# A change to a kernel

A Trainium2 kernel in raw Bass. Each change is traced through the code before it is run; then its result is given, and at the end why.

## The inputs

From the reference program:

~~~python
kernel_name = 'mk_flamingo_gated_d1_seqx_r4_4389c5'
~~~

The reference program's inputs, by name, type and shape:

~~~text
x: float32 [8, 256, 256]
ctx_1024: float32 [8, 256, 256]
mask_BxS2_bf1: bool [8, 256]
mask_BxSxS2_bf1: bool [8, 256, 256]
g_xattn: float32 [1]
g_ffn: float32 [1]
L0_xattn_Wq: float32 [256, 256]
L0_xattn_Wk: float32 [256, 256]
L0_xattn_Wv: float32 [256, 256]
L0_xattn_Wo: float32 [256, 256]
L0_xattn_bo: float32 [256]
L0_ffn_clip_x: float32 [1]
L0_ffn_clip_down: float32 [1]
L0_ffn_w_gate: float32 [704, 256]
L0_ffn_w_up: float32 [704, 256]
L0_ffn_w_down: float32 [256, 704]
~~~

## The kernel

This version passes the check below. Parts that the changes do not touch are left out, as marked.

~~~python
from contextlib import ExitStack
import concourse.bass as bass
from concourse import mybir
P = 128
ALU = mybir.AluOpType
ACT = mybir.ActivationFunctionType
AX = mybir.AxisListType
F32 = mybir.dt.float32
BF16 = mybir.dt.bfloat16
U8 = mybir.dt.uint8
MAGIC = 12582912.0
QMAX = 127.0
MASKED = 1e30
EPS = 1e-5
class Chain:
    def __init__(self, engine, sem):
        self.engine, self.sem, self.base, self.n = engine, sem, 0, 0
# ... lines 18 to 26 left out
    def loop(self, i, per_iteration):
        self.before = self.base + self.n
        self.per = per_iteration
        self.base, self.n = self.before + i * per_iteration, 0
    def end(self, iterations):
        assert self.n == self.per, (self.n, self.per)
        self.base, self.n = self.before + iterations * self.per, 0
def flamingo_block(nc, x, ctx_in, mask_rows, mask_full, g_xattn, g_ffn, Wq, Wk, Wv, Wo, bo,
                   clip_x, clip_down, w_gate, w_up, w_down, out):
    B, S, E = x.shape
    I = w_gate.shape[0]
    H = 16
    D = E // H
    EC = E // P
    QC = S // P
    NT = B * QC
    T = B * S
    IC = -(-I // P)
    ILAST = I - (IC - 1) * P
    GROUPS = H // 4
    TERM_GROUPS = ((0, 3, 0), (3, 2, 1), (5, 1, 2))
    HI, MID, LO = (0, 2), (1, 1), (2, 0)
    KR = 6 * D
    KM = KR + 2
    HH = H // 2
    NB = S // 32
    NCH = 4
    CW = T // NCH
# ... lines 55 to 69 stand in the diff
    scratch = nc.dram_tensor("qk_parts", (B, 10, E, S), BF16).ap()
    x_dram = x.rearrange("b (c p) e -> p (b c) e", p=P)
    ctx_dram = ctx_in.rearrange("b (c p) e -> p (b c) e", p=P)
    out_dram = out.rearrange("b (c p) e -> p (b c) e", p=P)
    with ExitStack() as stack:
        def sb(name, shape, dt=F32):
            return stack.enter_context(nc.sbuf_tensor(name, shape, dt))
        def pb(name, shape, dt=F32):
            return stack.enter_context(nc.psum_tensor(name, shape, dt))
        def sem(name):
            return stack.enter_context(nc.semaphore(name))
        x_rows = sb("x_rows", [P, NT, E])
        w_t = sb("w_t", [P, 4, EC, E])
        v_all = sb("v_all", [P, NT, E])
        v_cur = sb("v_cur", [P, 2, QC, H, 2 * D])
        mask_u8 = sb("mask_u8", [P, NT, S], U8)
        mask_bias = sb("mask_bias", [P, NT, S], BF16)
        wgu_rows = sb("wgu_rows", [P, 2, IC, E])
        wd_rows = sb("wd_rows", [P, EC, I])
        wgu_b = sb("wgu_b", [P, 2, IC, E], BF16)
        wd_b = sb("wd_b", [P, EC, I], BF16)
        wgu_t = sb("wgu_t", [P, 2, EC, IC * P], BF16)
        wd_t = sb("wd_t", [P, IC, E], BF16)
        ident_f = sb("ident_f", [P, P])
        ident_b = sb("ident_b", [P, P], BF16)
        ones_f = sb("ones_f", [P, P])
        tg_bo = sb("tg_bo", [P, E])
        wd_scale = sb("wd_scale", [P, E])
        wd_diag = sb("wd_diag", [P, EC, P])
        neg_max = sb("neg_max", [P, 2, QC, H])
        max_f = sb("max_f", [HH, 2, S])
        max_parts = sb("max_parts", [HH, 2, 2, S], BF16)
# ... lines 102 to 120 left out
        gate_x = sb("gate_x", [P, NT])
# ... lines 122 to 127 left out
        words = 2 * H * S // 2
        q_st = big[:, 0:words].bitcast(BF16).rearrange("p (a h s) -> p a h s", a=2, h=H)
        k_st = big[:, words:2 * words].bitcast(BF16).rearrange("p (a h s) -> p a h s", a=2, h=H)
        ctx_rows = big[:, 2 * words:2 * words + 2 * QC * E].rearrange("p (a c e) -> p a c e", a=2, c=QC)
        qk_st = big[:, 0:2 * words].bitcast(BF16).rearrange("p (w a h s) -> p w a h s", w=2, a=2, h=H)
        p_first = big[:, 2 * words:2 * words + HH * QC * S].rearrange("p (h c s) -> p h c s", h=HH, c=QC)
# ... lines 134 to 136 left out
        def part(size, first=False):
            used[0] = size if first else used[0] + size
            assert used[0] <= 8192
            return arena[:, used[0] - size:used[0]]
        w_rows = part(4 * EC * E, True).rearrange("p (w c e) -> p w c e", w=4, c=EC)
        xn = part(2 * QC * E).rearrange("p (a c e) -> p a c e", a=2, c=QC)
        xn_t = part(2 * EC * S).rearrange("p (a n) -> p a n", a=2)
        ctx_t = part(2 * EC * S).rearrange("p (a n) -> p a n", a=2)
        parts = part(2 * 2 * 3 * EC * S // 2).bitcast(BF16).rearrange("p (a w k n) -> p a w k n", a=2, w=2, k=3)
        resid = sb("resid", [P, 2, 2, EC * S])
        turned = part(2 * S, True).rearrange("p (g j r) -> p g j r", g=2, j=NB)
        att = part(S).rearrange("p (j g d) -> p j g d", j=NB, g=2)
        att_t = part(2 * EC * S).rearrange("p (a c s) -> p a c s", a=2, c=EC)
        out_scaled = part(QC * E).rearrange("p (c e) -> p c e", c=QC)
        p_second = part(HH * QC * S).rearrange("p (h c s) -> p h c s", h=HH, c=QC)
        xq = part(2 * CT * E, True).rearrange("p (a t e) -> p a t e", a=2, t=CT)
        xq_b = part(CT * E // 2).bitcast(BF16).rearrange("p (t e) -> p t e", t=CT)
# ... lines 154 to 159 left out
        bank_a = pb("bank_a", [P, 3, 512])
        bank_b = pb("bank_b", [P, 4, 512])
        bank_o = pb("bank_o", [P, 512])
        bank_m = bank_a[:, 2]
        spare = (bank_o, bank_m)
# ... lines 165 to 188 left out
        a_done, max_done = sem("a_done"), sem("max_done")
        mt_done, mf_done, mp_done = sem("mt_done"), sem("mf_done"), sem("mp_done")
        s_done, exp_done = sem("s_done"), sem("exp_done")
        v_ready = sem("v_ready")
        pv_done, turn_done = sem("pv_done"), sem("turn_done")
        at_done = sem("at_done")
        wo_done, x_res_ready, x2_done = sem("wo_done"), sem("x_res_ready"), sem("x2_done")
        out_scaled_done = sem("out_scaled_done")
        means_done, hat_done = sem("means_done"), sem("hat_done")
        row_done = sem("row_done")
        rs2_ready, amax_part, amax_spread, scale_ready = (
            sem("rs2_ready"), sem("amax_part"), sem("amax_spread"), sem("scale_ready"))
        poison_sum, x_over_scale, last_hat = sem("poison_sum"), sem("x_over_scale"), sem("last_hat")
        xq_ready, xq_tr, xq_t_ready = sem("xq_ready"), sem("xq_tr"), sem("xq_t_ready")
        pool_h_done, up_copied, pool_x = sem("pool_h_done"), sem("up_copied"), sem("pool_x")
        gate_done, up_done, silu_done, h_done = sem("gate_done"), sem("up_done"), sem("silu_done"), sem("h_done")
        pad_zero, h_scale_ready = sem("pad_zero"), sem("h_scale_ready")
        y_rounded, y_free, hq_ready = sem("y_rounded"), sem("y_free"), sem("hq_ready")
        down_done, y_scaled, x2_stored = sem("down_done"), sem("y_scaled"), sem("x2_stored")
        out_last, summed, row_sum, stored_act = sem("out_last"), sem("summed"), sem("row_sum"), sem("stored_act")
        dve_chain, pool_chain = sem("dve_chain"), sem("pool_chain")
        G, CLIP, TG, EXPC, SIG = (scal[:, n:n + 2] for n in (0, 2, 4, 6, 8))
        AMAX, S_X, INV_X, HMAX, S_H, INV_H, OUT_S, PSUM_, PALL, TMP, TMP2 = (scal[:, n:n + 1] for n in range(10, 21))
        block = stack.enter_context(nc.Block())
        def tiles(b):
            return slice(QC * b, QC * b + QC) if isinstance(b, int) else bass.ds(b * QC, QC)
        def tile(t):
# ... lines 216 to 240 stand in the diff
        def w_load(queue, n, w):
            queue.dma_start(w_rows[:, n], w.rearrange("(c p) e -> p c e", p=P)).then_inc(w_in[n], 16)
        def ctx_load(queue, b):
            if b >= 2:
                queue.wait_ge(ct_done, b - 1)
            queue.dma_start(ctx_rows[:, b % 2], ctx_dram[:, tiles(b)]).then_inc(c_in[b % 2], 16)
        def product_free(n, c):
            if c in POOL_CHUNKS:
                return pool_h_done, 2 * n + (c // 3 + 1)
            return h_done, 4 * n + (DVE_CHUNKS.index(c) + 1)
        def hats(n):
            return v_all[:, n * CT:(n + 1) * CT].rearrange("p t e -> p (t e)")
        def alone(engine):
            engine.sem_inc(carrier, 1)
        def pairs(engine, first, last, step):
            with engine.Fori(0, (last - first + 1) // 2) as i:
                step(i * 2 + first, first % 2, i)
                step(i * 2 + (first + 1), 1 - first % 2, i)
        @block.sync
        def _(sp):
            def x_load(b):
                if b >= 2:
                    sp.wait_ge(x_in[b % 2], 16 * (b // 2))
                sp.dma_start(x_rows[:, tiles(b)], x_dram[:, tiles(b)]).then_inc(x_in[b % 2], 16)
            for p in range(2):
                sp.sem_inc(parts_out[p], 16)
            x_load(0)
# ... lines 268 to 287 left out
            def stack_load(b, p, quarter):
                h = slice(4 * quarter, 4 * quarter + 4)
                for at, n, k in TERM_GROUPS:
                    pair = scratch[tile(b), 0:2 * (3 + k)].rearrange("a (w k) (d h) s -> (a k d) w h s", w=2, h=H)
                    sp.dma_start(qk_st[at * D:(at + n) * D, :, p, h], pair[0:n * D, :, h]
                                 ).then_inc(stack_in[p][quarter], 16)
            def max_rows(b, p, half):
                sp.wait_ge(mp_done, 2 * b + half + 1)
                for k in range(2):
                    sp.dma_start(q_st[KR + k:KR + k + 1, p, HH * half:HH * half + HH],
                                 max_parts[:, half, k]).then_inc(max_in[half], 16)
            for b in range(B):
# ... lines 300 to 308 left out
                if 2 <= b <= 5:
                    first, half = divmod(b - 2, 2)
                    sp.wait_ge(parts_out[first], 32)
                    stack_load(first, first, 2 * half)
                    stack_load(first, first, 2 * half + 1)
            for p in range(2):
                sp.wait_ge(parts_out[p], 16 + 16 * B // 2)
            def step(b, p, i=None, ahead=True, after=True):
                max_rows(b, p, 1)
                for quarter in range(4):
                    if quarter == 2 and ahead:
                        max_rows(b + 1, 1 - p, 0)
                    if after:
                        sp.wait_ge(s_done, H * b + 4 * quarter + 4)
# ... lines 323 to 327 left out
            step(7, 1, ahead=False, after=False)
# ... lines 329 to 341 left out
        def _(pool):
# ... lines 343 to 394 left out
            def v_copy(b, p):
                alone(pool)
                pool.tensor_copy(v_cur[:, p, :, :, 0:D],
                                 v_all[:, tiles(b)].rearrange("p c (h d) -> p c h d", h=H)).then_inc(v_ready, 1)
            def max_split(b, half):
                pool.wait_ge(mf_done, 2 * b + half + 1)
                alone(pool)
                chain.step(pool.tensor_copy(max_parts[:, half, 0], max_f[:, half]))
                pool.tensor_tensor(max_parts[:, half, 1], max_f[:, half], max_parts[:, half, 0],
                                   ALU.subtract).then_inc(mp_done, 1)
            def second_rstd(b, p):
                pool.wait_ge(means_done, b + 1)
                alone(pool)
                rstd(newton[:, 2], mv2_now[:, p, :, 1], newton[:, 0], newton[:, 1], rs2[:, tiles(b)]).then_inc(rs2_ready, 1)
            def hat(b, p):
                pool.wait_ge(v_ready, b + 1)
                pool.wait_ge(rs2_ready, b + 2)
                for c in range(QC):
                    t = tile(b * QC + c)
                    done = pool.tensor_scalar(v_all[:, t].squeeze(1), x_rows[:, t].squeeze(1), mv2_now[:, p, c, 0:1],
                                              rs2[:, t], ALU.subtract, ALU.mult)
                done.then_inc(hat_done, 1)
            def residual(b, c):
                pool.wait_ge(x_res_ready, b + 1)
                pool.wait_ge(out_scaled_done, QC * b + c + 1)
                t = tile(b * QC + c)
                pool.tensor_tensor(x_rows[:, t].squeeze(1), x_rows[:, t].squeeze(1), out_scaled[:, c], ALU.add
                                   ).then_inc(x2_done, 1)
            def add_bias(b):
                pool.tensor_tensor(x_rows[:, tiles(b)], x_rows[:, tiles(b)],
                                   tg_bo[:].unsqueeze(1).to_broadcast([P, QC, E]), ALU.add
                                   ).then_inc(x_res_ready, 1)
            def step(b, p):
                if b:
                    pool.wait_ge(max_in[1], 32 * b)
                max_split(b, 1)
                add_bias(b)
# ... lines 432 to 437 stand in the diff
                max_split(b + 1, 0)
                if b:
# ... lines 440 to 447 stand in the diff
            pool.wait_ge(consts, 1)
            v_copy(0, 0)
            lo_parts(6, 0)
            max_split(0, 0)
            lo_parts(7, 1)
            pool.wait_ge(tg_ready, 1)
            pool.wait_ge(v_stored, B + 1)
            for b in range(B - 1):
                step(b, b % 2)
# ... lines 457 to 462 stand in the diff
            second_rstd(B - 3, 1)
            hat(B - 3, 1)
            second_rstd(B - 2, 0)
            hat(B - 2, 0)
            second_rstd(B - 1, 1)
            pool.wait_ge(rs2_ready, B + 1)
            pool.wait_ge(pv_done, GROUPS * B)
            pool.memset(h_all[ILAST:P, IC - 1], 0.0).then_inc(pad_zero, 1)
            pool.wait_ge(pad_zero, 2)
            def over_scale(n):
                pool.tensor_scalar(xq[:, n % 2].rearrange("p t e -> p (t e)"), hats(n), INV_X, MAGIC, ALU.mult, ALU.add
                                   ).then_inc(pool_x, 1)
            pool.wait_ge(scale_ready, 1)
            pool.wait_ge(last_hat, 1)
            pool.wait_ge(xq_ready, 1)
            over_scale(2)
            for n in range(NCH):
                for m, c in enumerate(POOL_CHUNKS):
                    pool.wait_ge(silu_done, n * IC + c + 4)
                    pool.wait_ge(up_copied, 2 * n + m + 1)
                    pool.tensor_tensor(h_all[:, c, n * CW:(n + 1) * CW], up_scaled[:], silu[:, 1], ALU.mult
                                       ).then_inc(pool_h_done, 1)
                    if n == 0 and m == 0:
                        pool.wait_ge(xq_ready, 2)
                        over_scale(3)
            pool.wait_ge(x2_stored, 16 * ONTO)
            for b in range(ONTO):
# ... lines 490 to 496 left out
        def _(act):
# ... lines 498 to 502 left out
            def weight_copy(n):
                act.wait_ge(w_tr, n + 1)
                src = spare[n % 2][:].rearrange("p (c f) -> p c f", c=EC)
                if n < 2:
                    for c in range(EC):
                        done = act.activation(w_t[:, n, c].rearrange("p (d h) -> p d h", d=D),
                                              src[:, c].rearrange("p (h d) -> p d h", d=D), ACT.Copy)
                else:
                    done = act.activation(w_t[:, n], src, ACT.Copy)
                done.then_inc(w_ready, 1)
            def xt_copy(b, p):
                act.wait_ge(xt_done, b + 1)
                act.activation(xn_t[:, p], bank_b[:, p], ACT.Copy).then_inc(xn_t_ready, 1)
            def project(b, p, j, ahead=True, pieces=(0, 0, 0), middle=None):
                for w, done in enumerate((q_done, k_done)):
                    act.wait_ge(done, b + 1)
                    if w == 0:
                        act.wait_ge(parts_out[p], 16 * j + 16)
                    act.activation(parts[:, p, w, HI[w]], bank_a[:, w], ACT.Copy).then_inc(hi_done, 1)
                    if w == 0:
                        if middle:
                            middle()
                        round_weights(pieces[0], pieces[1])
                for w in range(2):
                    act.wait_ge(res_done, 2 * b + w + 3)
                    act.activation(parts[:, p, w, MID[w]], resid[:, p, w], ACT.Copy).then_inc(mid_done, 1)
                    if w == 0:
                        act.wait_ge(v_done, b + 1)
                        act.activation(v_all[:, tiles(b)], bank_o[:].rearrange("p (c e) -> p c e", c=QC), ACT.Copy
                                       ).then_inc(v_stored, 1)
                if ahead:
                    xt_copy(b + 2, p)
                round_weights(pieces[1], pieces[2])
            for n in range(2):
                weight_copy(n)
            xt_copy(0, 0)
            weight_copy(2)
            xt_copy(1, 1)
            act.wait_ge(consts, 3)
            def max_copy(b, half, start=False):
# ... lines 543 to 549 stand in the diff
            weight_pieces += [(wd_rows[:, c], 2 * IC + c, P) for c in range(EC)]
            def round_weights(first, last):
                if last > first:
                    act.wait_ge(w_scaled, 1)
                for rows, n, r in weight_pieces[first:last]:
                    act.activation(rows, rows, ACT.Identity, scale=w_inv[0:r, n:n + 1], bias=magic[0:r]
                                   ).then_inc(w_rounded, 1)
            def mask_biases(b):
                act.wait_ge(mask_in, 16)
                t = bass.ds(b * (2 * QC), 2 * QC)
                act.activation(mask_bias[:, t], mask_u8[:, t], ACT.Identity, scale=MASKED, bias=minus_masked[:]
                               ).then_inc(mask_ready, 1)
            def project_and_mask(b, p, j):
                project(b, p, j)
                mask_biases(b)
            pairs(act, 0, 3, project_and_mask)
            act.wait_ge(small_in, 80)
            act.activation(TG, G, ACT.Tanh).then_inc(tanhs, 1)
            act.activation(EXPC, CLIP, ACT.Exp, scale=-1.0).then_inc(tanhs, 1)
            project(4, 0, 2)
            act.wait_ge(ffn_w_in, 80)
            project(5, 1, 2, pieces=(0, 1, 2))
            weight_copy(3)
            project(6, 0, 3, ahead=False, pieces=(2, 3, 5))
            project(7, 1, 3, ahead=False, pieces=(5, 6, 8), middle=lambda: max_copy(0, 0, True))
            def exp(b, h):
# ... lines 576 to 589 stand in the diff
                bank = bank_b[:, n % 2].bitcast(BF16)
                if n < 6:
                    g, c = n // 3, 2 * (n % 3)
                    w = min(2 * P, I - c * P)
                    act.activation(wgu_t[:, g, :, c * P:c * P + w],
                                   bank[:, 0:2 * EC * P].rearrange("p (k f) -> p k f", k=EC)[:, :, 0:w],
                                   ACT.Copy).then_inc(wq_ready, 1)
                elif n < 9:
                    c = 2 * (n - 6)
                    w = 2 if n < 8 else 1
                    act.activation(wd_t[:, c:c + w], bank[:, 0:w * E].rearrange("p (c e) -> p c e", c=w),
# ... lines 601 to 620 stand in the diff
                        ffn_weights(h - HH - 1)
            for b in range(7):
                step(b, b % 2)
            step(7, 1, ahead=False)
            act.wait_ge(gate_ready, 1)
            for n in range(7, 10):
                ffn_weights(n)
            act.activation(scal[:, 21:22], magic[:], ACT.Silu)
            act.wait_ge(rs2_ready, B + 1)
            act.wait_ge(row_done, B)
            for c in range(QC):
                t = (B - 1) * QC + c
                done = act.activation(v_all[:, t], v_all[:, t], ACT.Copy, scale=rs2[:, t:t + 1])
            done.then_inc(last_hat, 1)
            act.wait_ge(scale_ready, 1)
            def xq_copy(n):
                act.wait_ge(xq_tr, n + 1)
                act.activation(xq_t[:, :, bass.ds(n * CW, CW)],
                               bank_m[:].bitcast(BF16).rearrange("p (k t) -> p k t", k=EC), ACT.Copy
                               ).then_inc(xq_t_ready, 1)
            def silus(n, copy=True):
                for c in range(IC):
                    u = n * IC + c
                    r = P if c < IC - 1 else ILAST
                    act.wait_ge(gate_done, u + 1)
                    act.wait_ge(*product_free(n, c))
                    act.activation(silu[0:r, c % 3], bank_b[0:r, c % 3], ACT.Silu,
                                   scale=w_scale_x[0:r, c:c + 1]).then_inc(silu_done, 1)
                    if c in POOL_CHUNKS:
                        act.wait_ge(up_done, u + 1)
                        act.activation(up_scaled[:], bank_a[:, 0], ACT.Copy, scale=w_scale_x[:, IC + c:IC + c + 1]
# ... lines 652 to 654 left out
            act.activation(xq[:, 1].rearrange("p t e -> p (t e)"), hats(1), ACT.Identity, scale=INV_X, bias=magic[:]
# ... lines 656 to 661 left out
            with act.Fori(0, NCH) as n:
                for q in range(CT):
                    t = n * CT + q
                    act.wait_ge(y_free, t + 1)
                    act.activation(h_round[:, q], h_all[:, :, bass.ds(t * P, P)], ACT.Identity,
                                   scale=INV_H, bias=magic[:]).then_inc(y_rounded, 1)
# ... lines 668 to 671 left out
        def _(dve):
# ... lines 673 to 698 left out
            def maxima(b, p, h, bank):
                dve.wait_ge(a_done, H * b + h + 1)
                dve.tensor_reduce(neg_max[:, p, :, h], bank.rearrange("p (c s) -> p c s", c=QC),
                                  axis=AX.X, op=ALU.max, negate=True).then_inc(max_done, 1)
            def project(b, p, j, xs=True, st=True):
# ... lines 704 to 707 left out
                for w in range(2):
                    dve.wait_ge(hi_done, 2 * b + w + 1)
                    dve.tensor_tensor(resid[:, p, w], bank_a[:, w], parts[:, p, w, HI[w]], ALU.subtract
# ... lines 711 to 747 left out
            chain.step(dve.tensor_tensor(poison[:], mask_sum[:], bank_m[:, 0:NT], ALU.min))
            dve.tensor_copy(full_rows[:], bank_m[:, NT:NT + 1]).then_inc(full_ready, 1)
# ... lines 750 to 756 left out
            dve.tensor_scalar(gate_x[:], poison[:], TG[:, 0:1], None, ALU.add).then_inc(gate_ready, 1)
# ... lines 758 to 761 left out
            def project_and_maxima(b, p, first):
                for w in range(2):
# ... lines 764 to 766 left out
                    dve.tensor_tensor(resid[:, p, w], bank_a[:, w], parts[:, p, w, HI[w]], ALU.subtract
# ... lines 768 to 772 left out
            def turn(b, pair, g=slice(0, 2)):
                dve.wait_ge(pv_done, GROUPS * b + 2 * pair + g.stop)
                done = dve.transpose(turned[:, g].rearrange("p g j r -> p (g j r)"), bank_o[:, g.start * S:g.stop * S])
# ... lines 776 to 784 left out
            def back(b, p, pair):
                chain.wait()
                if pair == 0 and not (isinstance(b, int) and b < 2):
                    dve.wait_ge(wo_done, QC * (b - 1))
                dve.transpose(att_t[:, p, pair], att[:].rearrange("p j g d -> p (j g d)")).then_inc(at_done, 1)
            def residual(b):
                dve.wait_ge(x_res_ready, b + 1)
                for c in range(QC):
                    t = b * QC + c
                    dve.wait_ge(wo_done, QC * b + c + 1)
                    dve.scalar_tensor_tensor(x_rows[:, t], bank_b[:, 2 + c, 0:E], gate_x[:, t:t + 1],
                                             x_rows[:, t], ALU.mult, ALU.add).then_inc(x2_done, 1)
# ... lines 797 to 800 left out
            def row_means(b, p):
                chain.wait()
                if not (isinstance(b, int) and b == 0):
# ... lines 804 to 821 left out
            def whole_weights(u):
# ... lines 823 to 829 left out
                if u == 3:
                    chain.wait()
                    for whole, _ in ranges:
# ... lines 833 to 839 left out
            def other(what, b, p):
                if what[0] == "row_max":
                    row_maxima(b)
                elif what[0] == "means":
                    row_means(b, p)
                elif what[0] == "stats":
                    row_stats(b, what[1])
                elif what[0] == "turn":
                    turn(b, what[1])
                elif what[0] == "rec":
                    reciprocals(b, what[1])
                elif what[0] == "scale":
                    scale_heads()
                else:
                    back(b, p, what[1])
            def step(b, p, known=B):
                for h in range(H):
                    for what, of, q in at_head(DVE_AT, h, b, p, known):
                        other(what, of, q)
                    maxima(b + 1, 1 - p, h, bank_b[:, h % 4])
            def last_step(b, p):
                weights_at = {1: 0, 3: 1, 7: 2, 8: 3, 15: 4}
                for h in range(H):
                    for what, of, q in at_head(DVE_AT, h, b, p):
                        other(what, of, q)
# ... lines 865 to 882 left out
            residual(7)
# ... lines 884 to 889 left out
            chain.step(dve.tensor_reduce(PALL, bank_o[:, E:E + P], axis=AX.X, op=ALU.add))
            chain.then(dve.tensor_tensor(SIG[:, 0:1], SIG[:, 0:1], PALL, ALU.add))
            dve.tensor_copy(wd_scale[:], bank_o[:, 0:E]).then_inc(wd_scale_ready, 1)
# ... lines 893 to 898 left out
            chain.step(dve.tensor_reduce(AMAX, bank_m[:, 0:P], axis=AX.X, op=ALU.max))
# ... lines 900 to 902 left out
            def quantise(n, a):
                dve.wait_ge(xq_tr, n)
                if isinstance(n, int):
# ... lines 906 to 918 left out
            up_banks = (bank_b[:, 3], bank_a[:, 0], bank_a[:, 1])
            dve.wait_ge(pad_zero, 2)
            def h_maximum(n, c):
# ... lines 922 to 924 left out
                else:
                    dve.wait_ge(h_done, 4 * n + DVE_CHUNKS.index(c) + 3)
                chain.then(dve.tensor_reduce(h_max[0:r, tile(u)], h_all[0:r, c, bass.ds(n * CW, CW)], axis=AX.X, op=ALU.max,
                                             apply_absolute_value=True))
            def products(n, ahead=False):
                for c, maxima_of in zip(DVE_CHUNKS, ((), (0,), (2, 1), (3,))):
# ... lines 931 to 938 left out
                    if ahead and c == 3:
                        quantise(n + 2, n)
                    if ahead and c == IC - 1:
# ... lines 942 to 944 left out
            with dve.Fori(0, 2) as n:
                chain.loop(n, IC + 1)
                products(n, ahead=True)
# ... lines 948 to 953 left out
            chain.step(dve.tensor_reduce(HMAX, bank_m[:, 0:P], axis=AX.X, op=ALU.max))
# ... lines 955 to 976 left out
            def scale_down(b):
# ... lines 978 to 980 left out
                dve.tensor_tensor(v_all[:, tiles(b)], bank_b[:, b % 4].rearrange("p (c e) -> p c e", c=QC),
                                  wd_scale[:].unsqueeze(1).to_broadcast([P, QC, E]), ALU.mult
# ... lines 983 to 993 left out
        def _(pe):
            mm, tr = nc.tensor.matmul, nc.tensor.transpose
            pe.wait_ge(idents, 4)
            def weight_tr(n):
# ... lines 998 to 1002 left out
                for k in range(EC):
                    for f in range(EC):
                        done = tr(spare[n % 2][:, k * E + f * P:k * E + (f + 1) * P],
                                  rows[:, f, k * P:(k + 1) * P], ident_f[:])
                done.then_inc(w_tr, 1)
            def x_tr(b, p, j):
                pe.wait_ge(xn_ready, b + 1)
                for k in range(EC):
                    for c in range(QC):
                        done = tr(bank_b[:, p, k * S + c * P:k * S + (c + 1) * P],
# ... lines 1013 to 1015 left out
                for k in range(EC):
                    for c in range(QC):
                        done = tr(bank_b[:, 2 + p, k * S + c * P:k * S + (c + 1) * P],
                                  ctx_rows[:, p, c, k * P:(k + 1) * P], ident_f[:])
                done.then_inc(ct_done, 1)
            def max_tr(b, p, half, to, used):
                if used:
                    pe.wait_ge(*used)
                pe.wait_ge(max_done, H * b + HH * (half + 1))
                for c in range(QC):
                    done = tr(to[0:HH, c * P:(c + 1) * P], neg_max[:, p, c, HH * half:HH * (half + 1)], ident_f[:])
                done.then_inc(mt_done, 1)
            def early_scores(h, masked):
# ... lines 1029 to 1037 left out
                for c in range(QC):
                    to = bank_b[:, h % 4, c * S:(c + 1) * S]
                    done = mm(to, q_st[0:KR, 0, h, c * P:(c + 1) * P], k_st[0:KR, 0, h], start=True, stop=not masked)
                    if masked:
                        done = mm(to, ident_b[:], mask_bias[:, c], start=False, stop=True)
                done.then_inc(a_done, 1)
            def project(b, p, j, ahead=True, between=None):
                for w, (src, ready, done) in enumerate(((xn_t, xn_t_ready, q_done), (ctx_t, ctx_t_ready, k_done))):
                    pe.wait_ge(ready, b + 1)
                    pe.wait_ge(res_done, 2 * b + w + 1)
                    for f in range(EC):
                        for k in range(EC):
                            last = mm(bank_a[:, w, f * S:(f + 1) * S], w_t[:, w, k, f * P:(f + 1) * P],
                                      src[:, p, k * S:(k + 1) * S], start=(k == 0), stop=(k == EC - 1))
# ... lines 1052 to 1056 left out
                for c in range(QC):
                    for k in range(EC):
                        last = mm(bank_o[:, c * E:(c + 1) * E], ctx_t[:, p, k * S + c * P:k * S + (c + 1) * P],
# ... lines 1060 to 1064 left out
                if ahead:
# ... lines 1066 to 1079 left out
            tr(bank_m[:, 0:NT], pad_f[:], ident_f[0:NT, 0:NT])
            mm(bank_m[:, NT:NT + 1], ones_f[:], mask_all[:], start=True, stop=True).then_inc(full_counted, 1)
            project(5, 1, 2)
            def project_and_scores(b, p, j, first, masked):
                def scores(n):
                    early_scores(first + n, masked)
                    if first and n == 1:
                        max_tr(0, 0, 0, bank_m, (w_ready, 4))
                project(b, p, j, ahead=False, between=scores)
                for n in range(6, HH):
                    scores(n)
            def ffn_weights(n):
                if n == 0:
                    pe.wait_ge(w_whole, 1)
                    pe.wait_ge(max_done, B * H)
                bank = bank_b[:, n % 2].bitcast(BF16)
                if n >= 2:
                    pe.wait_ge(wq_ready, n - 1)
                if n < 6:
                    g = n // 3
                    for k in range(EC):
                        for a in range(2):
                            c = 2 * (n % 3) + a
                            r = P if c < IC - 1 else ILAST
                            done = tr(bank[:, (2 * k + a) * P:(2 * k + a) * P + r],
                                      wgu_b[0:r, g, c, k * P:(k + 1) * P], ident_b[0:r, 0:r])
                else:
                    cs = ((0, 1), (2, 3), (4,), (5,))[n - 6]
                    for a, c in enumerate(cs):
                        r = P if c < IC - 1 else ILAST
                        for f in range(EC):
                            done = tr(bank[0:r, a * E + f * P:a * E + (f + 1) * P],
                                      wd_b[:, f, c * P:c * P + r], ident_b[:])
                done.then_inc(wq_tr, 1)
            def attend(masked):
                def scores_for_max(b, p, j, h):
                    if h % 4 == 0:
                        pe.wait_ge(stack_in[p][h // 4], 48 * j + 48)
                    pe.wait_ge(max_done, H * b + h - 3)
                    for c in range(QC):
                        to = bank_b[:, h % 4, c * S:(c + 1) * S]
                        done = mm(to, q_st[0:KR, p, h, c * P:(c + 1) * P], k_st[0:KR, p, h], start=True,
                                  stop=not masked)
                        if masked:
                            done = mm(to, ident_b[:], mask_bias[:, tile(b * QC + c)].squeeze(1), start=False, stop=True)
                    done.then_inc(a_done, 1)
                def scores_for_exp(b, p, h, known):
                    if h % HH == 0:
                        pe.wait_ge(max_in[h // HH], 32 * b + 32)
                    used = ring_free(b, ("exp", h), known)
# ... lines 1130 to 1136 stand in the diff
                            done = mm(to[:, c * P:(c + 1) * P],
                                      mask_bias[:, tile(b * QC + c), k * P:(k + 1) * P].squeeze(1), ident_b[:],
                                      start=False, stop=(c == QC - 1))
                    done.then_inc(s_done, 1)
                def product_with_v(b, p, g, start=False):
                    if g == 0:
                        pe.wait_ge(v_ready, b + 1)
                    pe.wait_ge(exp_done, H * b + 4 * g + 4)
                    if g % 2 == 0 and not start:
                        pe.wait_ge(turn_done, 2 * b + g // 2)
                    for k in range(QC):
                        for n in range(4):
                            h = 4 * g + n
                            done = mm(bank_o[n * 2 * D:(n + 1) * 2 * D, g % 2 * S:(g % 2 + 1) * S], v_cur[:, p, k, h],
                                      probabilities(h)[:, k], start=(k == 0), stop=(k == QC - 1))
                    done.then_inc(pv_done, 1)
                def project_out(b, p, c, to, used):
                    if used:
                        pe.wait_ge(*used)
                    pe.wait_ge(at_done, 2 * b + 2)
                    for f in range(EC):
# ... lines 1158 to 1172 stand in the diff
                    for h in range(H):
                        scores_for_exp(b, p, h, known)
                        if h + AHEAD < H:
                            if ahead:
# ... lines 1177 to 1184 stand in the diff
                            ffn_weights(h - HH - 1)
                project_and_scores(6, 0, 3, 0, masked)
                project_and_scores(7, 1, 3, HH, masked)
                pe.wait_ge(ones_rows, 1)
                pe.wait_ge(res_done, 2 * B + 2)
                pe.wait_ge(v_stored, B + 1)
                for h in range(AHEAD):
                    scores_for_max(1, 1, 0, h)
                step(0, 0, 0, 0)
                step(1, 1, 0, 1)
                with pe.Fori(0, 2) as i:
                    step(i * 2 + 2, 0, i + 1)
                    step(i * 2 + 3, 1, i + 1)
                step(6, 0, 3, 6, after=False)
                step(7, 1, 3, 7, ahead=False, after=False)
                pe.wait_ge(turn_done, 2 * B)
                product_with_v(7, 1, 3)
                for n in range(7, 10):
                    ffn_weights(n)
                for c in range(QC):
                    project_out(7, 1, c, bank_b[:, 2 + c], None)
            pe.wait_ge(full_ready, 1)
            weight_tr(3)
            full = pe.value_load(full_rows[0:1, 0:1], min_val=0, max_val=P * S)
            with pe.If(full == P * S):
                attend(False)
            with pe.Else():
                attend(True)
            pe.wait_ge(x2_done, QC * B)
            def spread(to, column):
                return tr(to, column.to_broadcast([P, P]), ident_f[:])
            pe.wait_ge(diag_ready, 1)
            pe.wait_ge(poison_sum, 1)
            mm(bank_o[:, 0:E], ones_f[:], wd_diag[:].rearrange("p c e -> p (c e)"), start=True, stop=True)
            spread(bank_o[:, E:E + P], PSUM_).then_inc(diag_done, 1)
            pe.wait_ge(wq_ready, 10)
            pe.wait_ge(amax_part, 1)
            spread(bank_m[:, 0:P], TMP).then_inc(amax_spread, 1)
            pe.wait_ge(wd_scale_ready, 1)
            def xq_transpose(n):
                pe.wait_ge(xq_ready, n + 1)
                bank = bank_m[:].bitcast(BF16)
                for k in range(EC):
                    for t in range(CT):
                        done = tr(bank[:, k * CW + t * P:k * CW + (t + 1) * P], xq_b[:, t, k * P:(k + 1) * P],
# ... lines 1230 to 1232 left out
            up_banks = (bank_b[:, 3], bank_a[:, 0], bank_a[:, 1])
            def gate_up(n, ahead=True):
                pe.wait_ge(xq_t_ready, n + 1)
                for c in range(IC):
                    r, u = (P if c < IC - 1 else ILAST), n * IC + c
                    for g, (to, free, done) in enumerate((
# ... lines 1239 to 1242 left out
                        for k in range(EC):
                            last = mm(to, wgu_t[:, g, k, c * P:c * P + r], xq_t[:, k, bass.ds(n * CW, CW)],
                                      start=(k == 0), stop=(k == EC - 1))
                        last.then_inc(done, 1)
                    if ahead and c == 2:
# ... lines 1248 to 1250 left out
            gate_up(NCH - 1, ahead=False)
            pe.wait_ge(amax_part, 2)
            spread(bank_m[:, 0:P], TMP2).then_inc(amax_spread, 1)
            def down(n, p, i=None):
                for q in range(2):
                    b = n * 2 + q
                    pe.wait_ge(y_scaled, b + 1)
                    for c in range(QC):
                        pe.wait_ge(hq_ready, b * QC + c + 1)
                        for f in range(IC):
                            last = mm(bank_b[:, 2 * p + q, c * E:(c + 1) * E],
                                      hq[:, f, bass.ds(b * S + c * P, P)], wd_t[:, f],
# ... lines 1263 to 1287 left out
~~~

## The check

Each version is built for the chip and then run in the instruction-level simulator with its race detector on. The run must end, and the outputs must be finite and agree with the reference within bounds. A version can fail by a data race, a semaphore race, a deadlock, NaN or inf, wrong values, a read of memory that it has not written, or a refusal by the build. The simulator fills memory that was never written with NaN and refuses most reads of bytes that still belong to an earlier tile. The race detector takes semaphore waits and drains, with what follows from them, as order. Queue order serves between TensorE's matmuls and transposes, except in the row-tile case below; on another engine it does not order a compute instruction's write after an earlier compute instruction's read, whatever the distance. It also counts as data races, when nothing orders them, two engines on one PSUM bank and 32-partition quadrant, reads included; two matmuls from different row tiles of one tiling mode into one bank and quadrant; and two Pool instructions in which different Q7 cores both read or both write the same 16 partitions, the cores being counted from each operand's start partition. A wait on an engine's compute instruction covers its earlier compute instructions. Most reads of SBUF or PSUM bytes last written under another tensor's name are refused, padding included.

## Change 1, to the kernel above

~~~diff
--- before.py
+++ after.py
@@ -55,15 +55,18 @@
     CT = CW // P
     ONTO = 5
     AHEAD = 2
-    PE_AT = {"max_tr": 1, ("pv", 1): H + 1, ("out", 0): H + 6, "next_max_tr": 9, ("pv", 0): 9, ("out", 1): H + 12}
+    PE_AT = {"max_tr": 1, ("pv", 1): H + 1, ("out", 1): 2 * H + 3, "next_max_tr": 9, ("pv", 0): 9,
+             ("out", 0): H + 11}
     DVE_AT = {("row_max", 0): 4 * H + 4, ("turn", 1): H + 4, ("rec", 1): H + 5, ("scale", 1): H + 5, ("back", 1): H + 6,
               ("stats", 0): 2 * H + 12, ("stats", 1): 2 * H + 12, ("turn", 0): 12,
               ("rec", 0): 13, ("means", 0): 2 * H + 13, ("scale", 0): 13, ("back", 0): 14}
-    ACT_AT = {"max": 1, ("scaled", 0): H + 6, "next_max": 9, ("scaled", 1): H + 12}
-    RING = (("exp", 0), ("exp", 1), "max_tr", *(("exp", h) for h in range(2, 7)), ("out", 0),
-            *(("exp", h) for h in range(7, 10)), "next_max_tr", *(("exp", h) for h in range(10, 13)), ("out", 1),
-            *(("exp", h) for h in range(13, H)), None)
-    assert len(RING) % 3 == 0
+    ACT_AT = {"max": 1, ("scaled", 1): 2 * H + 3, "next_max": 9, ("scaled", 0): H + 11}
+    PE_LAST = {"max_tr": 1, ("pv", 1): H + 1, ("out", 1): 2 * H + 1, ("out", 0): H + 6, ("out", 2): H + 7, ("pv", 0): 9}
+    ACT_LAST = {"max": 1, ("scaled", 1): 2 * H + 1, ("scaled", 0): H + 6, ("scaled", 2): H + 7}
+    RING, LAST = ([slot for h in range(H) for slot in (("exp", h), *(what for what, at in places.items() if at % H == h
+                                                                   and what[0] != "pv"))]
+                  for places in (PE_AT, PE_LAST))
+    RING += [None] * (-len(RING) % 3)
     POOL_CHUNKS, DVE_CHUNKS = (1, 4), (0, 2, 3, 5)
     SCALE = float(D) ** -0.5
     assert E == 2 * P and S == 2 * P and D == 16 and CW == 512
@@ -216,25 +219,29 @@
             return slice(t, t + 1) if isinstance(t, int) else bass.ds(t, 1)
         def probabilities(h):
             return p_first[:, h] if h < HH else p_second[:, h - HH]
-        def ring_bank(what):
-            return bank_a[:, RING.index(what) % 3]
+        def ring_of(b):
+            return LAST if isinstance(b, int) and b == B - 1 else RING
+        def ring_bank(b, what):
+            return bank_a[:, ring_of(b).index(what) % 3]
         def ring_free(b, what, known):
-            i = RING.index(what)
+            ring = ring_of(b)
+            i = ring.index(what)
             while True:
                 i -= 3
                 if i < 0:
-                    i, b, known = i + len(RING), b - 1, known - 1
+                    ring, b, known = RING, b - 1, known - 1
+                    i += len(ring)
                 if known < 0:
                     return (mf_done, 1) if i % 3 == 2 else None
-                before = RING[i]
+                before = ring[i]
                 if before == "max_tr":
                     return mf_done, 2 * b + 2
-                if before == "next_max_tr" and known != B - 1:
+                if before == "next_max_tr":
                     return mf_done, 2 * b + 3
                 if before and before[0] == "exp":
                     return exp_done, H * b + before[1] + 1
-                if before and before[0] == "out" and known:
-                    return out_scaled_done, QC * (b - 1) + before[1] + 1
+                if before and before[0] == "out" and known >= (1, 2, 1)[before[1]]:
+                    return out_scaled_done, QC * b + (-1, -2, 0)[before[1]]
         def at_head(places, h, b, p, known=B, ahead=True):
             return [(what, b - at // H if at >= H else b, (p, 1 - p)[at // H % 2]) for what, at in places.items()
                     if at % H == h and at // H <= known and (ahead or "next" not in what)]
@@ -432,6 +439,8 @@
                 if b:
                     pool.wait_ge(pv_done, GROUPS * b)
                 v_copy(b + 1, 1 - p)
+                if b >= 2:
+                    residual(b - 2, 1)
                 if b >= 3:
                     hat(b - 3, 1 - p)
                 pool.wait_ge(max_in[0], 32 * (b + 1))
@@ -440,8 +449,6 @@
                     residual(b - 1, 0)
                 if b >= 2:
                     second_rstd(b - 2, p)
-                if b:
-                    residual(b - 1, 1)
             project(4, 0)
             lo_parts(5, 1)
             pool.wait_ge(v_stored, 2)
@@ -457,6 +464,7 @@
             pool.wait_ge(max_in[1], 32 * (B - 1))
             max_split(B - 1, 1)
             add_bias(B - 1)
+            residual(B - 3, 1)
             hat(B - 4, 0)
             residual(B - 2, 0)
             residual(B - 2, 1)
@@ -543,7 +551,7 @@
                 act.wait_ge(mt_done, 2 * b + half + 1)
                 if not start:
                     act.wait_ge(mp_done, 2 * b + half - 1)
-                src = bank_m if start and not half else ring_bank("max_tr" if half else "next_max_tr")
+                src = bank_m if start and not half else ring_bank(b - 1 + half, "max_tr" if half else "next_max_tr")
                 act.activation(max_f[:, half], src[0:HH, 0:S], ACT.Copy).then_inc(mf_done, 1)
             weight_pieces = [(wgu_rows[0:r, g, c], g * IC + c, r) for g in range(2) for c in range(IC)
                              for r in [P if c < IC - 1 else ILAST]]
@@ -576,14 +584,14 @@
                 act.wait_ge(s_done, H * b + h + 1)
                 if b:
                     act.wait_ge(pv_done, GROUPS * (b - 1) + h // 4 + 1)
-                act.activation(probabilities(h), ring_bank(("exp", h)).rearrange("p (c s) -> p c s", c=QC), ACT.Exp,
+                act.activation(probabilities(h), ring_bank(b, ("exp", h)).rearrange("p (c s) -> p c s", c=QC), ACT.Exp,
                                scale=SCALE).then_inc(exp_done, 1)
-            def scaled_out(b, c):
+            def scaled_out(b, c, bank):
                 act.wait_ge(wo_done, QC * b + c + 1)
                 if b:
                     act.wait_ge(x2_done, QC * (b - 1) + c + 1)
                 t = b * QC + c
-                act.activation(out_scaled[:, c], ring_bank(("out", c))[:, 0:E], ACT.Copy, scale=gate_x[:, t:t + 1]
+                act.activation(out_scaled[:, c], bank[:, 0:E], ACT.Copy, scale=gate_x[:, t:t + 1]
                                ).then_inc(out_scaled_done, 1)
             def ffn_weights(n):
                 act.wait_ge(wq_tr, n + 1)
@@ -601,20 +609,20 @@
                                    ACT.Copy).then_inc(wq_ready, 1)
                 else:
                     act.activation(wd_t[0:ILAST, IC - 1], bank[0:ILAST, 0:E], ACT.Copy).then_inc(wq_ready, 1)
-            def other(what, b, start=False):
+            def other(what, b, of, start=False):
                 if what == "max":
                     max_copy(b, 1, start)
                 elif what == "next_max":
                     max_copy(b + 1, 0)
                 else:
-                    scaled_out(b, what[1])
+                    scaled_out(of, min(what[1], 1), ring_bank(b, ("out", what[1])))
             def step(b, p, ahead=True):
                 if b == 0:
                     act.wait_ge(parts_out[0], 16 + 16 * B // 2)
                 for h in range(H):
                     exp(b, h)
-                    for what, of, _ in at_head(ACT_AT, h, b, p, b, ahead):
-                        other(what, of, b == 0)
+                    for what, of, _ in at_head(ACT_AT if ahead else ACT_LAST, h, b, p, b, ahead):
+                        other(what, b, of, b == 0)
                     if h == 3 and 1 <= b < 7:
                         round_weights(b + 7, b + 8)
                     if not ahead and h > HH:
@@ -1130,7 +1138,7 @@
                     if used:
                         pe.wait_ge(*used)
                     for k in range(QC):
-                        to = ring_bank(("exp", h))[:, k * S:(k + 1) * S]
+                        to = ring_bank(b, ("exp", h))[:, k * S:(k + 1) * S]
                         done = mm(to, k_st[0:KM, p, h, k * P:(k + 1) * P], q_st[0:KM, p, h], start=True,
                                   stop=not masked)
                         for c in range(QC if masked else 0):
@@ -1158,15 +1166,14 @@
                         done = mm(to[:, 0:E], att_t[:, p, f, c * P:(c + 1) * P], w_t[:, 3, f],
                                   start=(f == 0), stop=(f == EC - 1))
                     done.then_inc(wo_done, 1)
-                def other(what, b, p, of, known):
+                def other(what, b, p, of, q, known):
                     if what == "max_tr":
-                        max_tr(b, p, 1, ring_bank(what), ring_free(b, what, known))
+                        max_tr(b, p, 1, ring_bank(b, what), ring_free(b, what, known))
                     elif what == "next_max_tr":
-                        max_tr(b + 1, 1 - p, 0, ring_bank(what), ring_free(b, what, known))
+                        max_tr(b + 1, 1 - p, 0, ring_bank(b, what), ring_free(b, what, known))
                     elif what[0] == "out":
-                        project_out(of, 1 - p, what[1], ring_bank(what), ring_free(b, what, known))
+                        project_out(of, q, min(what[1], 1), ring_bank(b, what), ring_free(b, what, known))
                     else:
-                        q = 1 - p if what[1] else p
                         for g in range(2 * what[1], 2 * what[1] + 2):
                             product_with_v(of, q, g, known == 0 and g == 0)
                 def step(b, p, j, known=2 * B, ahead=True, after=True):
@@ -1177,8 +1184,8 @@
                                 scores_for_max(b + 1, 1 - p, j + p, h + AHEAD)
                         elif after:
                             scores_for_max(b + 2, p, j + 1, h + AHEAD - H)
-                        for what, of, _ in at_head(PE_AT, h, b, p, known, ahead):
-                            other(what, b, p, of, known)
+                        for what, of, q in at_head(PE_AT if ahead else PE_LAST, h, b, p, known, ahead):
+                            other(what, b, p, of, q, known)
                         if not ahead and h == H - 2:
                             product_with_v(b, p, 2)
                         if not ahead and h > HH:
~~~

### Trace

1. Hunks in order.
 - Constants: PE_AT moves ("out",1) to 2H+3=35 and ("out",0) to H+11=27. ACT_AT moves in step. PE_LAST and ACT_LAST are new. RING and LAST are generated, and RING is padded to a multiple of 3. Banks: bank_a[0..2].
 - `ring_of`, `ring_bank(b, what)`, `ring_free`: bank choice and waits on mf_done, exp_done, out_scaled_done.
 - Pool step: `residual(b - 2, 1)` now sits after `v_copy`; `residual(b - 1, 1)` is removed from the end. The tail gains `residual(B - 3, 1)`. Touches x_rows, out_scaled, x2_done.
 - ACT `max_copy`, `exp`, `scaled_out`, `other`, `step`: bank lookups and the last-step table.
 - PE `scores_for_exp`, `other`, `step`: the same, with q passed from `at_head`.

2. The rings by hand. RING: exp0 0, exp1 1, max_tr 2, exp2 3, exp3 4, out1 5, exp4..exp9 6..11, next_max_tr 12, exp10 13, exp11 14, out0 15, exp12..exp15 16..19, None 20. Length is 21. LAST: exp0 0, exp1 1, max_tr 2, out1 3, exp2..exp6 4..8, out0 9, exp7 10, out2 11, exp8..exp15 12..19. Length is 20, with nothing after it. The filter `what[0] != "pv"` sees "m" or "n" for the strings, so they stay. At head 1 of PE_LAST the dict order is max_tr, pv, out1, and LAST has max_tr before out1. ACT_LAST has max before scaled1. Issue and ring order agree.

3. Is every RING reuse gated by the true last reader? exp0 goes to 18 of b-1 (exp14) and exp1 to 19 (exp15). max_tr goes to 20 (None), then 17: exp13, `H * b + before[1] + 1` with the reduced b. out1 (5) goes to max_tr, mf_done 2b+2, which is the copy of (b,1). exp6 (8) goes to out1: QC*b-2. That slot holds batch b-2, c=1, whose count is 2(b-2)+2 = 2b-2, equal. out0 (15) goes to next_max_tr, mf_done 2b+3, the count of (b+1,0). exp14 (18) goes to out0: 2b-1, and batch b-1, c=0 gives 2(b-1)+1, equal. All remaining slots reach an exp three places back. Closed.

4. Early trips. Step 0, known=0: out0 and out1 are not issued, since `at // H <= known` fails. exp6 skips out1 (0 < 2) to max_tr, mf_done 2; exp14 skips out0 to next_max_tr, mf_done 3. The first max_tr steps to i=20 with known=-1, and 20%3=2 returns (mf_done,1), the reader of bank_m. Step 1, known=1: out0 runs, exp14 waits out_scaled_done 1; out1 does not run and exp6 falls back to mf_done 4. Step 2: exp6 waits 2, met by scaled (0,1) at its head 3. Closed.

5. Step 7. Wrap-around uses `ring = RING; i += len(ring)`, 21, so the bank residue is kept: max_tr 2 to 20 to 17. out1 (3) goes to exp0, 113. exp3 (5) goes to max_tr, mf_done 16. exp4 (6) goes to out1: 14-2=12, and batch 5, c=1 is 12. exp8 (12) goes to out0: 13, batch 6, c=0 is 13. exp10 (14) goes to out2: 14+0, batch 6, c=1 is 14. Dropping the `known != B - 1` test is safe because LAST holds no next_max_tr. For symbolic b, `isinstance(b, int)` is false and RING is used, which suits Fori steps 2 to 5; step 6 is an int but not 7.

6. Do ACT and PE name the same bank? `max_copy(b + 1, 0)` reads `ring_bank(b - 1 + half, ...)`, which for argument b+1 and half 0 is step b. In step 6 that is RING's next_max_tr, bank 0, on both sides. `max_copy(7, 1)` looks in LAST, bank 2, as PE does. scaled_out takes `ring_bank(b, ("out", what[1]))` with b the step, and `min(what[1], 1)` as c on both engines. The start copy takes bank_m without the lookup. Closed.

7. Parity and att_t. For out1, at//H=2, so q is p and batch b-2 has parity p. For out0 and out2, at//H=1 gives 1-p. Could `back` overwrite att_t[p] before the later out1 reads it? DVE back(b, pair 0) runs at head 14 and waits `wo_done, QC * (b - 1)` = 2b-2. wo_done runs (0,0)=1, (0,1)=2, (1,0)=3, and so on, so 2b-2 is out(b-2,1), issued at PE head 3 of step b, or head 1 in step 7. Pair 1 follows on DVE behind that wait. The overwrite is ordered and the producer comes early enough.

8. out_scaled and x2_done. Pool order is step 1: (0,0); step 2: (0,1),(1,0); step 6: (4,1),(5,0); tail: (5,1),(6,0),(6,1). Counts 1 to 14 arise in order. ACT scaled(b-2,1) waits x2_done 2(b-3)+2=2b-4, which is residual(b-3,1) in Pool step b-1. scaled(b-1,0) waits 2b-3, residual(b-2,0), also in step b-1. In step 7 scaled2 waits 12, Pool's new tail line, which itself needs out_scaled_done 12 from ACT head 1. No circle.

9. Could Pool's earlier residual block its own feeders? In step b it stands before max_split(b+1,0), and waits out_scaled_done 2b-2 from ACT head 3. ACT head 3 needs PE heads 0 to 3: max_in[0] at 32b+32, fed by max_split(b,0) in Pool step b-1; mt_done of (b,1); and pv_done 4b from PE head 1, where v_ready b was given in step b-1. None needs Pool past max_split(b,1). max_split(b,1) and v_copy(b+1) precede the residual. `residual(b - 1, 0)` waits 2b-1 from ACT head 11; ACT heads 8 to 11 need max_in[1] from max_split(b,1), already done, and next_max's mp_done 2b+1 is max_split(b,0). Closed.

10. DVE statistics of batch b-2 stand at head 12 of step b. Their wait is in left-out lines; batch b-2's rows need x2_done 2b-2, raised by Pool at about head 3 of the same step. second_rstd(b-2) is later on Pool, waiting means_done b-1 from DVE head 13. In step 7, batch 5's statistics need 12, given before hat(4) and second_rstd(5). So the order is consistent on the printed lines.

11. Pool hazards of the moved residual. It reads x_rows after add_bias(b-2) with `x_res_ready, b + 1` evaluated at b-2, and reads out_scaled behind its own wait. The neighbouring hat(b-3) touches other tiles of x_rows, and v_all. All operands are SBUF on 128 partitions, legal for Pool.

12. After the ring. The last occupants are exp13 bank 2, exp14 bank 0, exp15 bank 1. The later PE write to bank_m waits wq_ready 10, raised by ACT after all its step 7 work, so the later bank_a writes in PE order are covered too. ffn_weights and project_out(7) use bank_b, which the rings never touch.

13. Weighing. The riskiest new access is exp10's matmul of step 7 into bank 2 over out2, while ACT may still be reading it; out_scaled_done 14 from the (…,0) entry closes it. Next is the att_t overwrite, closed by wo_done 2b-2. No fault was found in banks, counts or progress; the residual doubt is DVE's left-out waits. The forecast is that the version passes.

Verdict before the run: it passes the check (chance of passing: 88 in 100).

### Result

The version passed the check.

## Why change 1 passed

A near version failed with a data race:

~~~text
PsumBankConflict: PSUM bank conflict (core 0): Activation READ(bank_a) and the earlier PE WRITE(bank_a) both use PSUM bank 2, partitions 0-31, and nothing orders them: the earlier instruction is PE instruction #958 and engine Activation is only synchronized with PE instructions through #956.
Prior Instruction I-4156 :  PE Matmult out=[dt.float32@bank_a_set+1024:[[1536, 128], [1, 256]]] in=[dt.float32@w_t_set+1792:[[2048, 128], [1, 256]], dt.float32@arena_set+1024:[[8192, 128], [1, 128]]] start_tensor_calc=False stop_tensor_calc=True tile_size=(128, 128) tile_position=(0, 0)  update:S[wo_done]++1
[cut]
~~~

From that version to this one (the hunks that bear on the fault; one other is left out):

~~~diff
--- before.py
+++ after.py
@@ -617,5 +616,5 @@
                     max_copy(b + 1, 0)
                 else:
-                    scaled_out(of, what[1] % 2, ring_bank(b, ("out", what[1])))
+                    scaled_out(of, min(what[1], 1), ring_bank(b, ("out", what[1])))
             def step(b, p, ahead=True):
                 if b == 0:
@@ -1174,5 +1173,5 @@
                         max_tr(b + 1, 1 - p, 0, ring_bank(b, what), ring_free(b, what, known))
                     elif what[0] == "out":
-                        project_out(of, q, what[1] % 2, ring_bank(b, what), ring_free(b, what, known))
+                        project_out(of, q, min(what[1], 1), ring_bank(b, what), ring_free(b, what, known))
                     else:
                         for g in range(2 * what[1], 2 * what[1] + 2):
~~~

The easiest place to break is step 7, where ("out", 2) must mean row tile c = 1 of batch 6. LAST puts it at index 11, bank 2. `min(what[1], 1)` gives c = 1 on both engines: PE raises wo_done to 14, and ACT's `act.wait_ge(wo_done, QC * b + c + 1)` asks for 12 + 1 + 1 = 14 before it reads the bank.

The near version wrote `what[1] % 2`, so 2 became c = 0. ACT then waited for 13, which the earlier ("out", 0) had already met.

The message fits exactly. The output offset 1024 is bank 2, which LAST's ("out", 2), index 11, uses. The moving operand's offset 1792 is w_t[3, f = 1]. The stationary operand's arena offset 1024 is att_t (start 768) with p = 0, f = 1, c = 0, and c = 0 in bank 2 leaves only ("out", 2). Its `update:S[wo_done]` marks the last matmul of that product, #958. ACT was covered only through #956, likely exp 7's last matmul.

The rule comes from the message and the stated check, and the Trainium skill's PSUM page agrees: two engines may not use one bank and quadrant unordered. A pass in the simulator says nothing more about the chip. With c = 0, batch 6's second row tile would also never be projected in that version (not run).

The trace in hindsight. The forecast was right. Step 6 decided it: `min(what[1], 1)` as c on both engines, with the 14 recounted in step 5. The trace did not set ACT's wo_done wait of 14 beside it, and step 13 ranked the reuse of the bank above the read of it.

Step 9 is false in "v_ready b was given in step b-1": v_copy(b + 1) runs in Pool step b and brings v_ready to b + 2, so the value b comes from v_copy(b - 1) in step b - 2, or before the loop for b = 1. The conclusion stands, since that is earlier.

Step 10 rested on DVE's left-out waits; the pass settles that doubt, and the one repeated in step 13, for the simulator.

To carry over. When a table key doubles as an index and gains a third entry, evaluate the mapping for that entry on every engine, and check that the consumer's semaphore value is the one raised by the producer of that very bank.
